# A change to a kernel

A Trainium2 kernel in raw Bass. Each change is traced through the code before it is run; then its result is given, and at the end why.

## The inputs

From the reference program:

~~~python
kernel_name = 'mk_prb_d1_jaxref_r8_b76f73'
~~~

The reference program's inputs, by name, type and shape:

~~~text
L0_attn_u: float32 [4, 512, 128]
L0_attn_W_in: float32 [128, 812]
L0_attn_W_out: float32 [256, 128]
L0_attn_dt_bias: float32 [4]
L0_attn_B_bias: float32 [4, 128]
L0_attn_C_bias: float32 [4, 128]
L0_attn_B_norm_w: float32 [128]
L0_attn_C_norm_w: float32 [128]
L0_attn_D: float32 [4]
L0_ffn_Wr: float32 [128, 16]
L0_ffn_br: float32 [16]
L0_ffn_W1: float32 [16, 128, 512]
L0_ffn_W3: float32 [16, 128, 512]
L0_ffn_W2: float32 [16, 512, 128]
L0_ffn_gamma: float32 [16, 128]
L0_ffn_beta: float32 [16, 128]
~~~

## The kernel

This version passes the check below. Parts that the changes do not touch are left out, as marked.

~~~python
import concourse.bass as bass
from concourse import mybir
from contextlib import ExitStack
def build(nc, A_u, A_Win, A_Wout, A_dtb, A_Bb, A_Cb, A_Bw, A_Cw, A_D, A_Wr, A_br, A_W1, A_W3, A_W2,
          A_gamma, A_beta, A_out):
    fp32, bf16, i32 = mybir.dt.float32, mybir.dt.bfloat16, mybir.dt.int32
    ALU = mybir.AluOpType
    ACT = mybir.ActivationFunctionType
    X = mybir.AxisListType.X
    P = 128
    NBATCH, SEQ, DM = A_u.shape
    NT = NBATCH * SEQ // P
    TB = SEQ // P
    T = NT * P
    NH, DS = A_Bb.shape
    DI = A_Wout.shape[0]
    HD = DI // NH
    NA = (A_Win.shape[1] - 2 * DI - 2 * DS - 3 * NH)
    NE, _, F = A_W1.shape
    FC = F // P
    TOPK = 2
    ZX, BC = 2 * DI, 2 * DS
    NARROW = 3 * NH + NA + NE
    WIDE = ZX + BC
    NB = (TOPK * T - NE) // P + NE
    LOADED = NB + 2
    NROWS = LOADED * P
    ROW = DM + 2
    HALF = 3
    SLOTS = 2 * HALF
    PAIRS = (NT - 2) // 2
    BEFORE = 2 + HALF
    assert NT % 2 == 0 and NA == 32
    assert BEFORE + SLOTS * PAIRS == NB
    PRE = 8640
    EPS = 1e-5
    A_FLOOR = 1e-4
    MAGIC = 1.5 * 2.0 ** 23
    INV_2PI = 0.15915494309189535
    TWO_PI = 6.2831845
    HALF_PI = 1.5707963267948966
    TINY = 1e-37
    NEG = -1e30
    rows_dram = nc.dram_tensor("rows_dram", [NROWS, ROW], fp32, kind="Internal").ap()
    res_dram = nc.dram_tensor("res_dram", [TOPK * T + NROWS, DM], fp32, kind="Internal").ap()
    ctx = ExitStack()
    with ctx:
        def sb(name, shape, dt=fp32):
            return ctx.enter_context(nc.sbuf_tensor(name, shape, dt))
        def sem(name):
            return ctx.enter_context(nc.semaphore(name))
        def sems(name, n):
            return [sem(f"{name}{j}") for j in range(n)]
        bank = [ctx.enter_context(nc.psum_tensor(f"bank{i}", [P, 512], fp32)) for i in range(8)]
        w_up = sb("w_up", [P, HALF, 2, F])
        w2 = sb("w2", [P, NE, FC, DM])
        w_in = sb("w_in", [P, WIDE + NARROW])
# ... lines 58 to 67 left out
        mhalf = sb("mhalf", [P, NT])
        half_pi = sb("half_pi", [P, 1])
        acc = sb("acc", [P, NT, DM])
# ... lines 71 to 84 left out
        xt_s = sb("xt_s", [P, P])
# ... lines 86 to 142 left out
        stats = scratch([P, NT, 6])
        mvx = scratch([P, NT, 2])
        vx = scratch([P, NT])
        rx = scratch([P, NT])
# ... lines 147 to 179 left out
        beta_e = scratch([P, DM])[0:NE]
        assert used[0] <= PRE, used[0]
        combT = sb("combT", [NE, 4, TB * P])
        x_in = sems("x_in", NBATCH)
# ... lines 184 to 187 left out
        var_ready, rstd_ready, xn_ready, xnT_psum, xnT_ready, nar_psum, nar_ready = (sem(n) for n in (
            "var_ready", "rstd_ready", "xn_ready", "xnT_psum", "xnT_ready", "nar_psum", "nar_ready"))
# ... lines 190 to 194 left out
        row_meta, sent, comb_ready, combT_psum, combT_ready, beta_psum, acc_ready, turns_cut = (sem(n) for n in (
            "row_meta", "sent", "comb_ready", "combT_psum", "combT_ready", "beta_psum", "acc_ready", "turns_cut"))
# ... lines 197 to 201 left out
                 " score_psum sd_ready x_ready xd_ready xs_ready gate_ready inter_psum intra_psum state_psum"
                 " state_dec state_ready y1_ready y2_ready y3_ready y_ready yT_psum yT_ready out_psum acc_done")
        s = {n: sem(n) for n in names.split()}
        fnames = ("blkT_psum blkT_ready h1_psum h3_psum gl_ready hm_ready y_psum"
                  " st_ready mv_ready ve_ready rstd_ready rw_ready yc_ready res_ready")
        f = {n: sem("f_" + n) for n in fnames.split()}
        blk_in, up_in, res_out = sems("f_blk_in", SLOTS), sems("f_up_in", SLOTS), sems("f_res_out", SLOTS)
        res_in = sems("res_in", 4)
        fin_a, fin_ready, out_done = (sem(n) for n in ("fin_a", "fin_ready", "out_done"))
        block = ctx.enter_context(nc.Block())
        def bc(ap, n, k):
            v = ap.unsqueeze(k + 1)
            shape = list(v.shape)
            shape[k + 1] = n
            return v.to_broadcast(shape)
        def num(blk_):
            j, i = blk_
            return SLOTS * i + (j + BEFORE)
        def cnt(blk_):
            j, i = blk_
            return SLOTS * i + (j + BEFORE + 1)
        def nth(blk_):
            j, i = blk_
            return i + 2 if j >= SLOTS - BEFORE else i + 1
        def shift_by(blk_, n):
            j, i = blk_
            return ((j + n) % SLOTS, i + (j + n) // SLOTS)
        def exists(blk_):
            n = num(blk_)
            return not isinstance(n, int) or 0 <= n < NB
        def loaded(blk_):
            n = num(blk_)
            return not isinstance(n, int) or 0 <= n < LOADED
        def again(eng, sem_, v):
            if not isinstance(v, int) or v > 0:
                eng.wait_ge(sem_, v)
        def weave(eng, iteration):
            iteration(0, [None] + [(SLOTS - BEFORE + j, -1) for j in range(BEFORE - HALF)])
            iteration(1, [(SLOTS - HALF + j, -1) for j in range(HALF)])
            with eng.Fori(0, PAIRS) as i:
                iteration(2 * i + 2, [(j, i) for j in range(HALF)])
                iteration(2 * i + 3, [(HALF + j, i) for j in range(HALF)])
            iteration(NT, [(j, PAIRS) for j in range(HALF)])
        def parts(t, blocks):
            first = not (isinstance(t, int) and t == NT)
            second = not (isinstance(t, int) and t == 0)
            return first, second, blocks + [None] * (HALF - len(blocks))
        def combT4(q):
            return combT[:, q, :]
        @block.sync
        def _(sp):
            x_v = A_u.rearrange("b (j p) d -> p (b j) d", p=P)
            for b in range(NBATCH):
                sp.dma_start(acc[:, b * TB:(b + 1) * TB, :], x_v[:, b * TB:(b + 1) * TB, :])\
                    .then_inc(x_in[b], 16)
            sp.dma_start(w_in[:, 0:WIDE + NARROW - NE], A_Win).then_inc(win_in, 16)
            sp.dma_start(w_in[:, WIDE + NARROW - NE:], A_Wr).then_inc(win_in, 16)
            sp.dma_start(w_out[:, :, :], A_Wout.rearrange("(c p) d -> p c d", p=P)).then_inc(small_in, 16)
            sp.dma_start(beta_e[:, :], A_beta).then_inc(small_in, 16)
            def spread(dst, src):
                sp.dma_start(dst, src.rearrange("(o n) -> o n", o=1).to_broadcast([P, src.shape[0]]))\
                    .then_inc(small_in, 16)
# ... lines 264 to 279 left out
            def load(blk_):
                b = num(blk_)
                sp.dma_start(blk[:, blk_[0], :], rows_dram[bass.ds(b * P, P), :]).then_inc(blk_in[blk_[0]], 16)
            def load_up(blk_):
                e = sp.value_load(blk_e[0:1, bass.ds(num(blk_), 1)], min_val=0, max_val=NE - 1)
                if exists(shift_by(blk_, -HALF)):
                    sp.wait_ge(f["h3_psum"], cnt(shift_by(blk_, -HALF)))
                for n, w in enumerate((A_W1, A_W3)):
                    sp.dma_start(w_up[:, blk_[0] % HALF, n, :], w[bass.ds(e, 1)].rearrange("o d f -> d (o f)"))\
                        .then_inc(up_in[blk_[0]], 16)
# ... lines 290 to 297 left out
            def refill(blk_):
                old = (blk_[0], blk_[1] - 1)
                sp.wait_ge(res_out[old[0]], 16 * nth(old))
                load(blk_)
                load_up(blk_)
# ... lines 303 to 308 left out
            for q in range(4):
                n = NT // 4
                if q == 0:
# ... lines 312 to 314 left out
                    sp.wait_ge(s["sd_ready"], NT)
                    sp.wait_ge(s["acc_done"], NT)
                for k in range(TOPK):
                    rv = res_dram[k * T:(k + 1) * T, :].rearrange("(t p) d -> p t d", p=P)
# ... lines 319 to 323 left out
            for q in range(4):
                n = NT // 4
                sp.wait_ge(fin_ready, q + 1)
                sp.dma_start(out_v[:, q * n:(q + 1) * n, :], acc[:, q * n:(q + 1) * n, :]).then_inc(out_done, 16)
            sp.wait_ge(out_done, 64)
        @block.gpsimd
        def _(pool):
# ... lines 331 to 336 left out
            g.iota(iota_e[:, :], [[1, NE]], base=0, channel_multiplier=0,
                   allow_small_or_imprecise_dtypes=True).then_inc(pool_step, 1)
            g.iota(iota_b[:, :], [[1, LOADED]], base=0, channel_multiplier=0,
                   allow_small_or_imprecise_dtypes=True).then_inc(pool_step, 1)
            pool.wait_ge(pool_step, 14)
            for m, cmp, fill, b0, cm, step in (
                    (ident, ALU.not_equal, 1.0, 0, 1, -1), (ident_h, ALU.not_equal, 1.0, 0, 1, -1),
                    (tri, ALU.is_ge, 0.0, 0, -1, 1), (tri_h, ALU.is_ge, 0.0, 0, -1, 1),
                    (low, ALU.is_gt, 0.0, 0, 1, -1), (shift, ALU.not_equal, 1.0, -1, 1, -1),
                    (wrap, ALU.not_equal, 1.0, P - 1, P, -1)):
                g.affine_select(out=m[:, :], in_=m[:, :], compare_op=cmp, fill=fill, base=b0,
                                pattern=[[step, P]], channel_multiplier=cm).then_inc(consts_set, 1)
            g.affine_select(out=neg_h[:, :, :], in_=neg_h[:, :, :], compare_op=ALU.is_gt, fill=NEG, base=0,
                            pattern=[[0, NH], [1, P]], channel_multiplier=-1).then_inc(consts_set, 1)
            pool.wait_ge(var_ready, 1)
            g.tensor_tensor(rx, vx, mhalf[:, :], ALU.pow).then_inc(rstd_ready, 1)
            g.memset(flat0, 0.0).then_inc(rows0_set, 1)
            pool.wait_ge(rows0_set, 1)
            g.iota(rows0[:, :, ROW - 1:ROW].bitcast(i32), [[P, LOADED], [1, 1]], base=TOPK * T,
                   channel_multiplier=1).then_inc(rows0_set, 1)
            g.iota(xrow[:, :, ROW - 1:ROW].bitcast(i32), [[P, NT], [1, 1]], base=0, channel_multiplier=1)\
                .then_inc(row_meta, 1)
            pool.wait_ge(row_meta, 2)
            pool.wait_ge(slots_ready, 1)
            pool.wait_ge(xn_ready, NT)
            pool.wait_ge(rows0_out, 16)
            for k in range(TOPK):
                if k:
                    pool.wait_ge(sent, 16 * NT)
                    g.tensor_copy(xrow[:, :, DM:DM + 1].rearrange("p t o -> p (t o)"), wtop[:, 1, :])\
                        .then_inc(row_meta, 1)
                    g.iota(xrow[:, :, ROW - 1:ROW].bitcast(i32), [[P, NT], [1, 1]], base=k * T,
                           channel_multiplier=1).then_inc(row_meta, 1)
                    pool.wait_ge(row_meta, 4)
                    pool.wait_ge(slots_ready, 2)
                for t in range(NT):
                    g.indirect_dma_start(out=rows_dram, in_=xrow[:, t, :], in_offset=None,
                                         out_offset=bass.IndirectOffsetOnAxis(ap=slots[:, k, t:t + 1], axis=0))\
                        .then_inc(sent, 16)
            def skip_x(u):
                pool.wait_ge(s["x_ready"], u + 1)
                again(pool, s["y3_ready"], u)
                g.tensor_tensor(xd_w[:, :, :], x_w[:, :, :], bc(dskip[:, :], HD, 1), ALU.mult)\
                    .then_inc(s["xd_ready"], 1)
            def rms_pow(t):
                pool.wait_ge(s["ms_ready"], t + 1)
                again(pool, s["bn_ready"], t)
                g.tensor_tensor(rms[:, :], ms[:, :], mhalf[:, 0:2], ALU.pow).then_inc(s["rms_ready"], 1)
            def bias_k(t):
                pool.wait_ge(s["bn_ready"], t + 1)
                again(pool, s["state_psum"], t)
                g.tensor_tensor(kq[:, 0], bc(bn_kq[:, 0, :], NH, 0), bias_kq[:, 0], ALU.add)\
                    .then_inc(s["k0_ready"], 1)
            def rot_sine(t):
                pool.wait_ge(s["k0_ready"], t + 1)
                pool.wait_ge(s["q0_ready"], t + 1)
                pool.wait_ge(s["trig_ready"], t + 1)
                again(pool, s["k_rot"], 2 * t)
                sn = bc(trig[:, 0, :, :], 2, 0)
                x1, x2 = kq[:, :, :, 0:NA], kq[:, :, :, NA:2 * NA]
                g.tensor_tensor(rot[:, 1], x2, sn, ALU.mult).then_inc(s["rot_pool"], 1)
                g.tensor_tensor(rot[:, 3], x1, sn, ALU.mult).then_inc(s["rot_pool"], 1)
            def finish(b):
                if not exists(b):
                    return
                pool.wait_ge(blk_in[b[0]], 16)
                pool.wait_ge(f["ve_ready"], cnt(b))
                again(pool, f["rw_ready"], num(b))
                g.tensor_tensor(rstd[:, :], mv[:, 1:2], mhalf[:, 0:1], ALU.pow).then_inc(f["rstd_ready"], 1)
                pool.wait_ge(f["rstd_ready"], cnt(b))
                again(pool, f["res_ready"], num(b))
                g.tensor_tensor(rw[:, :], rstd[:, :], blk[:, b[0], DM:DM + 1], ALU.mult).then_inc(f["rw_ready"], 1)
            def store(b):
                if not exists(b):
                    return
                pool.wait_ge(blk_in[b[0]], 16)
                pool.wait_ge(f["res_ready"], cnt(b))
                g.indirect_dma_start(out=res_dram, in_=res[:, b[0] % HALF, :], in_offset=None,
                                     out_offset=bass.IndirectOffsetOnAxis(
                                         ap=blk[:, b[0], ROW - 1:ROW].bitcast(i32), axis=0))\
                    .then_inc(res_out[b[0]], 16)
# ... lines 418 to 439 left out
        def _(pe):
# ... lines 441 to 478 left out
            W = NT * NH
            m(bank[2][:, 0:W], tri, a_v, start=True, stop=True)
            m(bank[2][:, W:2 * W], low, a_v, start=True, stop=True)
            m(bank[2][:, 2 * W:3 * W], ones, a_v, start=True, stop=True).then_inc(L_psum, 1)
            pe.wait_ge(bet_ready, 1)
            b4 = bet.rearrange("p (b j) h -> p b j h", j=TB)
            o4 = bank[3][:, 0:W].rearrange("p (b j h) -> p b j h", j=TB, h=NH)
            m(bank[3][:, 0:W], shift[:, :], bet.rearrange("p t h -> p (t h)"), start=True, stop=False)
            m(o4[:, :, 0:TB - 1, :], wrap[:, :], b4[:, :, 1:TB, :], start=False, stop=True).then_inc(betn_psum, 1)
            def sum_turns(b):
                pe.wait_ge(turns_ready, 1)
                if b >= 2:
                    pe.wait_ge(theta_ready, b - 1)
                v = turns[:, b * TB:(b + 1) * TB, :].rearrange("p j c -> p (j c)")
                q = tpre[:, b].rearrange("p j c -> p (j c)")
                m(bank[b % 2][:, :], tri, v, start=True, stop=False)
                m(bank[b % 2][:, P:], ones, q, start=False, stop=True).then_inc(theta_psum, 1)
            def sum_decays(t):
                out = bank[4 + t % 4]
                if t >= 4:
                    pe.wait_ge(decay_ready, NH * (t - 3))
                for h in range(NH):
                    m(out[:, h * P:(h + 1) * P], adt[:, t, h:h + 1].to_broadcast([P, P]), tri,
                      start=(h == 0), stop=False)
                m(out[:, :], ident_h[:, :], neg_h[:, :, :].rearrange("p h i -> p (h i)"),
                  start=False, stop=True).then_inc(arm_psum, 1)
            for t in range(NT):
                sum_decays(t)
                if t < NBATCH:
                    sum_turns(t)
            pe.wait_ge(theta_ready, NBATCH)
            pe.wait_ge(lnw_ready, 1)
            pe.wait_ge(decay_ready, NH * NT)
            def sum_betas(q):
                pe.wait_ge(combT_ready, q + 1)
                if q >= 2:
                    pe.wait_ge(acc_ready, q - 1)
                for c in range(TB):
                    m(bank[4 + q % 2][:, c * DM:(c + 1) * DM], combT4(q)[:, c * P:(c + 1) * P], beta_e[:, :],
                      start=True, stop=True).then_inc(beta_psum, 1)
            def project(t):
                pe.wait_ge(s["xt_ready"], t + 1)
                again(pe, s["yT_ready"], t - 1)
                again(pe, s["state_ready"], t - 1)
                m(bank[1][:, 0:BC], xt_s[:, :], w_in[:, ZX:WIDE], start=True, stop=True).then_inc(s["bc_psum"], 1)
                again(pe, s["x_ready"], t)
                again(pe, s["xs_ready"], t)
                m(bank[0][:, :], xt_s[:, :], w_in[:, 0:ZX], start=True, stop=True).then_inc(s["zx_psum"], 1)
            def turn_kq(t):
                pe.wait_ge(s["k_rot"], 2 * (t + 1))
                again(pe, s["sd_ready"], t)
                for h in range(NH):
                    last = nc.tensor.transpose(bank[2][:, h * P:(h + 1) * P], kq[:, 0, h, :], ident[:, :])
                last.then_inc(s["kT_psum"], 1)
                again(pe, s["y2_ready"], t)
                for h in range(NH):
                    last = nc.tensor.transpose(bank[3][:, h * P:(h + 1) * P], kq[:, 1, h, :], ident[:, :])
                last.then_inc(s["qT_psum"], 1)
            def state_product(t):
                pe.wait_ge(s["xs_ready"], t + 1)
                again(pe, s["state_ready"], t)
                again(pe, s["yT_ready"], t)
                for h in range(NH):
                    last = m(bank[1][:, DI + h * HD:DI + (h + 1) * HD], kq[:, 0, h, :], xs_w[:, h, :],
                             start=True, stop=True)
                last.then_inc(s["state_psum"], 1)
            def scores(u):
                pe.wait_ge(s["kT_ready"], u + 1)
                pe.wait_ge(s["qT_ready"], u + 1)
                for h in range(NH):
                    last = m(bank[2][:, h * P:(h + 1) * P], kqT[:, 0, h * P:(h + 1) * P],
                             kqT[:, 1, h * P:(h + 1) * P], start=True, stop=True)
                last.then_inc(s["score_psum"], 1)
            def inter(u):
                again(pe, s["state_ready"], u)
                again(pe, s["acc_done"], u)
                for h in range(NH):
                    last = m(bank[3][:, DI + h * HD:DI + (h + 1) * HD], kqT[:, 1, h * P:(h + 1) * P],
                             state[:, h, :], start=True, stop=True)
                last.then_inc(s["inter_psum"], 1)
            def intra(u):
                pe.wait_ge(s["sd_ready"], u + 1)
                pe.wait_ge(s["x_ready"], u + 1)
                for h in range(NH):
                    last = m(bank[3][:, h * HD:(h + 1) * HD], sd[:, h, :], x_w[:, h, :], start=True, stop=True)
                last.then_inc(s["intra_psum"], 1)
            def turn_y(u):
                pe.wait_ge(s["y_ready"], u + 1)
                if not isinstance(u, int) or u + 1 < NT:
                    pe.wait_ge(s["state_ready"], u + 1)
                for c in range(2):
                    last = nc.tensor.transpose(
                        bank[1][:, c * P:(c + 1) * P],
                        ysum[:, :, :].rearrange("p h d -> p (h d)")[:, c * P:(c + 1) * P], ident[:, :])
                last.then_inc(s["yT_psum"], 1)
            def project_out(u):
                pe.wait_ge(s["yT_ready"], u + 1)
                if not isinstance(u, int) or u + 1 < NT:
                    pe.wait_ge(s["qT_ready"], u + 2)
                for c in range(2):
                    last = m(bank[3][:, 0:DM], yT[:, c * P:(c + 1) * P], w_out[:, c, :],
                             start=(c == 0), stop=(c == 1))
                last.then_inc(s["out_psum"], 1)
            def turn_block(b):
                if loaded(b):
                    pe.wait_ge(blk_in[b[0]], 16 * nth(b))
                    again(pe, f["blkT_ready"], num(b))
                    nc.tensor.transpose(bank[6][:, 0:P], blk[:, b[0], 0:DM], ident[:, :])\
                        .then_inc(f["blkT_psum"], 1)
            def expert_of(b):
                return pe.value_load(blk_e[0:1, bass.ds(num(b), 1)], min_val=0, max_val=NE - 1)
            def up(b, n, out, done):
                for c in range(FC):
                    last = m(bank[out][:, c * P:(c + 1) * P], w_up[:, b[0] % HALF, n, c * P:(c + 1) * P],
                             blkT[:, b[0] % 2, :], start=True, stop=True)
                last.then_inc(f[done], 1)
            def rise(b):
                if exists(b):
                    pe.wait_ge(f["blkT_ready"], cnt(b))
                    pe.wait_ge(up_in[b[0]], 32 * nth(b))
                    again(pe, f["gl_ready"], num(b))
                    up(b, 0, 4, "h1_psum")
                    again(pe, f["hm_ready"], num(b))
                    up(b, 1, 5, "h3_psum")
            def down(b, e):
                if not exists(b):
                    return
                pe.wait_ge(f["hm_ready"], cnt(b))
                again(pe, f["yc_ready"], num(b))
                w = w2[:, bass.ds(e, 1), :, :].rearrange("p o c d -> p (o c) d")
                for c in range(FC):
                    last = m(bank[7][:, 0:DM], hm[:, b[0] % 2, c * P:(c + 1) * P], w[:, c, :],
                             start=(c == 0), stop=(c == FC - 1))
                last.then_inc(f["y_psum"], 1)
            def begin(b):
                turn_block(b)
                turn_block(shift_by(b, 1))
                pe.wait_ge(blk_e_ready, 1)
                pe.wait_ge(w2_in, 16 * 4)
            def iteration(t, blocks):
                first, second, (b0, b1, b2) = parts(t, blocks)
                begins, ends_ = isinstance(t, int) and t == 0, isinstance(t, int) and t == NT
                ep = shift_by(b0, -1) if b0 else None
                ep = ep and (ep, expert_of(ep))
                if first:
                    project(t)
                if b0:
                    rise(b0)
                if second:
                    scores(t - 1)
                if b0:
                    down(*ep)
                    turn_block(shift_by(b0, 2))
                if begins:
                    begin(b1)
                e0 = expert_of(b0) if b0 and exists(b0) else None
                if second:
                    inter(t - 1)
                if b1:
                    rise(b1)
                if second:
                    intra(t - 1)
                if b1:
                    down(shift_by(b1, -1), e0)
                    turn_block(shift_by(b1, 2))
                e1 = expert_of(b1) if b1 and exists(b1) else None
                if first:
                    turn_kq(t)
                if b2:
                    rise(b2)
                if second:
                    turn_y(t - 1)
                if b2:
                    down(shift_by(b2, -1), e1)
                    turn_block(shift_by(b2, 2))
                if first:
                    state_product(t)
                if second:
                    project_out(t - 1)
                if ends_:
                    for q in range(NBATCH):
                        sum_betas(q)
            weave(pe, iteration)
        @block.scalar
        def _(act):
            a = nc.scalar.activation
            nc.scalar.preload_act_table_set("natural_log_exp_and_others")
            for b in range(NBATCH):
                act.wait_ge(xnT_psum, TB * (b + 1))
                a(xnT[:, b * SEQ:(b + 1) * SEQ], bank[b][:, :], ACT.Copy).then_inc(xnT_ready, 1)
            per = NT // 2
# ... lines 670 to 678 left out
            for q in range(NBATCH):
                act.wait_ge(combT_psum, TB * (q + 1))
                a(combT4(q), bank[q % 2][0:NE, :], ACT.Copy).then_inc(combT_ready, 1)
            act.wait_ge(l_in, 1)
            a(sp_l, sp_u, ACT.Ln).then_inc(l_out, 1)
# ... lines 684 to 695 left out
            def sines(t):
                act.wait_ge(consts_set, 8)
                act.wait_ge(s["ang_ready"], t + 1)
                again(act, s["k_rot"], 2 * t)
                again(act, s["rot_pool"], 2 * t)
                a(trig[:, 0, :, :].rearrange("p h n -> p (h n)"), theta[:, bass.ds(t, 1), :].rearrange("p o c -> p (o c)"),
                  ACT.Sin, scale=TWO_PI)
                a(trig[:, 1, :, :].rearrange("p h n -> p (h n)"), ang[:, :], ACT.Sin, scale=-TWO_PI,
                  bias=half_pi[:, 0:1]).then_inc(s["trig_ready"], 1)
            def squares(t):
                act.wait_ge(s["bc_psum"], t + 1)
                again(act, s["k_rot"], 2 * t)
                for n in range(2):
                    a(flat_rot[:, n * DS:(n + 1) * DS], bank[1][:, n * DS:(n + 1) * DS], ACT.Square,
                      accum_out=ms[:, n:n + 1]).then_inc(s["sq_done"], 1)
            def out_kq(t):
                act.wait_ge(s["kT_psum"], t + 1)
                a(kqT[:, 0, :], bank[2][:, :], ACT.Copy).then_inc(s["kT_ready"], 1)
                act.wait_ge(s["qT_psum"], t + 1)
                a(kqT[:, 1, :], bank[3][:, :], ACT.Copy).then_inc(s["qT_ready"], 1)
            def gates(t):
                act.wait_ge(s["zx_psum"], t + 1)
                act.wait_ge(s["xs_ready"], t + 1)
                again(act, s["y_ready"], t)
                a(gate[:, :], bank[0][:, 0:DI], ACT.Silu).then_inc(s["gate_ready"], 1)
                again(act, s["intra_psum"], t)
                again(act, s["xd_ready"], t)
                a(x_w[:, :, :].rearrange("p h d -> p (h d)"), bank[0][:, DI:2 * DI], ACT.Copy)\
                    .then_inc(s["x_ready"], 1)
            def out_y(u):
                act.wait_ge(s["yT_psum"], u + 1)
                again(act, s["out_psum"], u)
                a(yT[:, :], bank[1][:, 0:DI], ACT.Copy).then_inc(s["yT_ready"], 1)
            def out_block(b):
                if loaded(b):
                    act.wait_ge(f["blkT_psum"], cnt(b))
                    a(blkT[:, b[0] % 2, :], bank[6][:, 0:P], ACT.Copy).then_inc(f["blkT_ready"], 1)
            def silu(b):
                if exists(b):
                    act.wait_ge(f["h1_psum"], cnt(b))
                    again(act, f["hm_ready"], num(b))
                    a(gl, bank[4][:, :], ACT.Silu).then_inc(f["gl_ready"], 1)
            def scale_y(b):
                if exists(b):
                    old = shift_by(b, -HALF)
                    act.wait_ge(f["rw_ready"], cnt(b))
                    act.wait_ge(f["yc_ready"], cnt(b))
                    if exists(old):
                        act.wait_ge(res_out[old[0]], 16 * nth(old))
                    a(res[:, b[0] % HALF, :], yc[:, :], ACT.Copy, scale=rw[:, 0:1]).then_inc(f["res_ready"], 1)
            def iteration(t, blocks):
# ... lines 747 to 754 left out
                        out_block(shift_by(b, 1))
                        silu(b)
                        scale_y(shift_by(b, -2))
                if b2:
                    out_block(shift_by(b2, 1))
                if first:
                    out_kq(t)
                if b2:
                    silu(b2)
                if second:
                    out_y(t - 1)
                if first:
                    gates(t)
                if b2:
                    scale_y(shift_by(b2, -2))
            weave(act, iteration)
        @block.vector
        def _(dve):
            v = nc.vector
            tt, ts, stt = v.tensor_tensor, v.tensor_scalar, v.scalar_tensor_tensor
            n = [0]
            def link(ins):
                n[0] += 1
                ins.then_inc(dve_step, 1)
                dve.wait_ge(dve_step, n[0])
            v.memset(state[:, :, :], 0.0)
            v.memset(zer, 0.0)
            for t in range(NT):
                if t % TB == 0:
                    dve.wait_ge(x_in[t // TB], 16)
                last = v.bn_stats(stats[:, t, :], acc[:, t, :])
            link(last)
            for t in range(NT):
                last = v.bn_aggr(mvx[:, t, :], stats[:, t, :])
            link(last)
            ts(vx, mvx[:, :, 1], EPS, None, ALU.add).then_inc(var_ready, 1)
            dve.wait_ge(rstd_ready, 1)
            for t in range(NT):
                ts(xrow[:, t, 0:DM], acc[:, t, :], mvx[:, t, 0:1], rx[:, t:t + 1], ALU.subtract, ALU.mult)\
                    .then_inc(xn_ready, 1)
            dve.wait_ge(small_in, 16 * 9)
            dve.wait_ge(nar_ready, 2)
            link(tt(lg, nar[:, :, NARROW - NE:], bc(br[:, :], NT, 0), ALU.add))
            link(v.tensor_reduce(m1, lg, X, ALU.max))
            def pick_top(src, mx, onehot):
                link(tt(rt, src, bc(mx, NE, 1), ALU.is_equal))
                link(stt(sc1, rt, -float(NE), bc(iota_e[:, :], NT, 0), ALU.mult, ALU.add))
                link(v.tensor_reduce(posb[:, 0, :], sc1, X, ALU.min))
                link(tt(onehot, sc1, bc(posb[:, 0, :], NE, 1), ALU.is_equal))
# ... lines 804 to 816 left out
            link(tt(wtop[:, 1, :], wtop[:, 0, :], e2, ALU.mult))
            v.tensor_copy(xrow[:, :, DM:DM + 1].rearrange("p t o -> p (t o)"), wtop[:, 0, :]).then_inc(row_meta, 1)
            dve.wait_ge(pos_psum, 1)
            link(ts(cnt_b, bank[1][:, 0:NE], 1.0 / P, (P - 1) / P - (P - 1) / (2.0 * P), ALU.mult, ALU.add))
# ... lines 821 to 830 left out
            link(v.tensor_reduce(blkf, cmpb, X, ALU.add))
            ts(blk_e[:, :], blkf, float(NE - 1), None, ALU.min).then_inc(blk_e_ready, 1)
            link(tt(comb, oh1, bc(wtop[:, 0, :], NE, 1), ALU.mult))
            link(tt(pick, oh2, bc(wtop[:, 1, :], NE, 1), ALU.mult))
# ... lines 835 to 838 left out
            link(ts(sp_u, sp_e, 1.0, None, ALU.add))
            ts(sp_x, sp_u, 1.0, None, ALU.subtract).then_inc(l_in, 1)
            dve.wait_ge(l_in, 1)
            link(tt(sp_e, sp_e, sp_x, ALU.subtract))
# ... lines 843 to 869 left out
            link(tt(coefG, own[:, :, :], g_t, ALU.add))
            ts(g_t, coefG, TINY, None, ALU.max).then_inc(g_ready, 1)
            dve.wait_ge(L_exp, 1)
            link(tt(wstate[:, :, :], coefG, eL[:, 1], ALU.mult))
# ... lines 874 to 880 left out
            def diagonal(t):
                dve.wait_ge(decay_ready, NH * (t + 1))
                for h in range(NH):
                    d_h = decay[:, t, h * P:(h + 1) * P]
                    stt(d_h, ident[:, :], own[:, t, h:h + 1], d_h, ALU.mult, ALU.add).then_inc(decay_done, 1)
            def cut_turns(b):
                dve.wait_ge(theta_psum, b + 1)
                again(dve, theta_ready, b)
                ts(cut_, bank[b % 2][:, :], MAGIC, -MAGIC, ALU.add, ALU.add).then_inc(turns_cut, 1)
                dve.wait_ge(turns_cut, b + 1)
                tt(theta[:, b * TB:(b + 1) * TB, :].rearrange("p j c -> p (j c)"), bank[b % 2][:, :], cut_,
                   ALU.subtract).then_inc(theta_ready, 1)
            def add_betas(q):
                dve.wait_ge(beta_psum, TB * (q + 1))
                a4 = acc[:, q * TB:(q + 1) * TB, :].rearrange("p t d -> p (t d)")
                tt(a4, a4, bank[4 + q % 2][:, :], ALU.add).then_inc(acc_ready, 1)
            for t in range(NT):
                if t < NBATCH:
                    cut_turns(t)
                diagonal(t)
            def at(tile, t, k=None):
                x = tile[:, bass.ds(t, 1), :] if k is None else tile[:, k, bass.ds(t, 1), :]
                return x.rearrange("p o h -> p (o h)")
            def token(t):
                again(dve, s["zx_psum"], t)
                ts(xt_s[:, :], xnT[:, bass.ds(t * P, P)], 1.0, None, ALU.mult).then_inc(s["xt_ready"], 1)
                again(dve, s["trig_ready"], t)
                th = theta[:, bass.ds(t, 1), :].rearrange("p o c -> p (o c)")
                stt(ang[:, :], th, -1.0, th, ALU.mult, ALU.max).then_inc(s["ang_ready"], 1)
            def mean_square(t):
                dve.wait_ge(s["sq_done"], 2 * (t + 1))
                again(dve, s["rms_ready"], t)
                ts(ms[:, :], ms[:, :], 1.0 / DS, EPS, ALU.mult, ALU.add).then_inc(s["ms_ready"], 1)
            def weigh(t):
                dve.wait_ge(s["zx_psum"], t + 1)
                again(dve, s["state_psum"], t)
                tt(xs_w[:, :, :], bank[0][:, DI:2 * DI].rearrange("p (h d) -> p h d", d=HD),
                   bc(at(wstate, t), HD, 1), ALU.mult).then_inc(s["xs_ready"], 1)
            def norm_kq(t):
                dve.wait_ge(s["rms_ready"], t + 1)
                for q in range(2):
                    last = stt(bn_kq[:, q, :], bank[1][:, q * DS:(q + 1) * DS], rms[:, q:q + 1], nw_kq[:, q, :],
                               ALU.mult, ALU.mult)
                last.then_inc(s["bn_ready"], 1)
                dve.wait_ge(s["bn_ready"], t + 1)
                again(dve, s["state_psum"], t)
                tt(kq[:, 1], bc(bn_kq[:, 1, :], NH, 0), bias_kq[:, 1], ALU.add).then_inc(s["q0_ready"], 1)
            def rot_cosine(t):
                dve.wait_ge(s["k0_ready"], t + 1)
                dve.wait_ge(s["q0_ready"], t + 1)
                dve.wait_ge(s["trig_ready"], t + 1)
                cs = bc(trig[:, 1, :, :], 2, 0)
                x1, x2 = kq[:, :, :, 0:NA], kq[:, :, :, NA:2 * NA]
                tt(rot[:, 0], x1, cs, ALU.mult).then_inc(s["rot_dve"], 1)
                tt(rot[:, 2], x2, cs, ALU.mult).then_inc(s["rot_dve"], 1)
            def rotate(t):
                dve.wait_ge(s["rot_dve"], 2 * (t + 1))
                dve.wait_ge(s["rot_pool"], 2 * (t + 1))
                x1, x2 = kq[:, :, :, 0:NA], kq[:, :, :, NA:2 * NA]
                tt(x1, rot[:, 0], rot[:, 1], ALU.subtract).then_inc(s["k_rot"], 1)
                tt(x2, rot[:, 2], rot[:, 3], ALU.add).then_inc(s["k_rot"], 1)
            def mask(u):
                dve.wait_ge(decay_done, NH * NT)
                dve.wait_ge(s["score_psum"], u + 1)
                if not isinstance(u, int) or u + 1 < NT:
                    dve.wait_ge(s["k0_ready"], u + 2)
                    dve.wait_ge(s["q0_ready"], u + 2)
                tt(sd[:, :, :].rearrange("p h i -> p (h i)"), bank[2][:, :],
                   decay[:, bass.ds(u, 1), :].rearrange("p o c -> p (o c)"), ALU.mult).then_inc(s["sd_ready"], 1)
            def from_state(u):
                dve.wait_ge(s["inter_psum"], u + 1)
                dve.wait_ge(s["intra_psum"], u + 1)
                again(dve, s["yT_psum"], u)
                tt(ysum[:, :, :], bank[3][:, DI:2 * DI].rearrange("p (h d) -> p h d", d=HD),
                   bc(at(eL, u, 0), HD, 1), ALU.mult).then_inc(s["y1_ready"], 1)
            def fade(u):
                dve.wait_ge(s["inter_psum"], u + 1)
                tt(state[:, :, :], state[:, :, :], bc(at(eL, u, 2), HD, 1), ALU.mult).then_inc(s["state_dec"], 1)
            def carry(u):
                dve.wait_ge(s["state_psum"], u + 1)
                dve.wait_ge(s["state_dec"], u + 1)
                tt(state[:, :, :], state[:, :, :], bank[1][:, DI:2 * DI].rearrange("p (h d) -> p h d", d=HD), ALU.add)\
                    .then_inc(s["state_ready"], 1)
            def join(u):
                dve.wait_ge(s["intra_psum"], u + 1)
                dve.wait_ge(s["y1_ready"], u + 1)
                tt(ysum[:, :, :], ysum[:, :, :], bank[3][:, 0:DI].rearrange("p (h d) -> p h d", d=HD), ALU.add)\
                    .then_inc(s["y2_ready"], 1)
            def gate_y(u):
                dve.wait_ge(s["y2_ready"], u + 1)
                dve.wait_ge(s["xd_ready"], u + 1)
                tt(ysum[:, :, :], ysum[:, :, :], xd_w[:, :, :], ALU.add).then_inc(s["y3_ready"], 1)
                dve.wait_ge(s["y3_ready"], u + 1)
                dve.wait_ge(s["gate_ready"], u + 1)
                tt(ysum[:, :, :].rearrange("p h d -> p (h d)"), ysum[:, :, :].rearrange("p h d -> p (h d)"),
                   gate[:, :], ALU.mult).then_inc(s["y_ready"], 1)
            def add_out(u):
                dve.wait_ge(s["out_psum"], u + 1)
                o = acc[:, bass.ds(u, 1), :].rearrange("p o d -> p (o d)")
                tt(o, o, bank[3][:, 0:DM], ALU.add).then_inc(s["acc_done"], 1)
            def product(b):
                if not exists(b):
                    return
                dve.wait_ge(f["h3_psum"], cnt(b))
                dve.wait_ge(f["gl_ready"], cnt(b))
                if exists(shift_by(b, -2)):
                    dve.wait_ge(f["y_psum"], cnt(shift_by(b, -2)))
                tt(hm[:, b[0] % 2, :], gl, bank[5][:, :], ALU.mult).then_inc(f["hm_ready"], 1)
            def norm_y(b):
                if not exists(b):
                    return
                e = dve.value_load(blk_e[0:1, bass.ds(num(b), 1)], min_val=0, max_val=NE - 1)
                dve.wait_ge(f["y_psum"], cnt(b))
                v.bn_stats(st6[:, :], bank[7][:, 0:DM]).then_inc(f["st_ready"], 1)
                dve.wait_ge(gam_in, 16)
                dve.wait_ge(f["st_ready"], cnt(b))
                again(dve, f["rstd_ready"], num(b))
                v.bn_aggr(mv[:, :], st6[:, :]).then_inc(f["mv_ready"], 1)
                dve.wait_ge(f["mv_ready"], cnt(b))
                ts(mv[:, 1:2], mv[:, 1:2], EPS, None, ALU.add).then_inc(f["ve_ready"], 1)
                again(dve, f["res_ready"], num(b))
                stt(yc[:, :], bank[7][:, 0:DM], mv[:, 0:1], gam[:, bass.ds(e, 1), :].rearrange("p o d -> p (o d)"),
                    ALU.subtract, ALU.mult).then_inc(f["yc_ready"], 1)
            def iteration(t, blocks):
                first, second, (b0, b1, b2) = parts(t, blocks)
                if isinstance(t, int) and t == 1:
                    dve.wait_ge(blk_e_ready, 1)
                    dve.wait_ge(gam_in, 16)
                if first:
                    token(t)
                if b0:
                    norm_y(shift_by(b0, -2))
                if not isinstance(t, int) or t >= 2:
                    add_out(t - 2)
                if first:
                    mean_square(t)
                    weigh(t)
                    norm_kq(t)
                if b0:
                    product(b0)
                if second:
                    mask(t - 1)
                if b1:
                    norm_y(shift_by(b1, -2))
                if first:
                    rot_cosine(t)
                if second and first:
                    fade(t - 1)
                if first:
                    rotate(t)
                if second:
                    from_state(t - 1)
                    join(t - 1)
                if b1:
                    product(b1)
                if second:
                    gate_y(t - 1)
                if second and first:
                    carry(t - 1)
                if b2:
                    norm_y(shift_by(b2, -2))
                    product(b2)
            weave(dve, iteration)
            add_out(NT - 1)
            for q in range(NBATCH):
                add_betas(q)
            q4 = NT // 4
            flat = acc[:, :, :].rearrange("p t d -> p (t d)")
            d = decay[:, :, :].rearrange("p t c -> p (t c)")
            dve.wait_ge(s["acc_done"], NT)
            for q in range(4):
                dve.wait_ge(res_in[q], 16 * TOPK)
                c = q * q4 * DM
                w = q4 * DM
                tt(flat[:, c:c + w], flat[:, c:c + w], d[:, c:c + w], ALU.add).then_inc(fin_a, 1)
                dve.wait_ge(fin_a, q + 1)
                tt(flat[:, c:c + w], flat[:, c:c + w], d[:, T + c:T + c + w], ALU.add).then_inc(fin_ready, 1)
_INS = ['L0_attn_u', 'L0_attn_W_in', 'L0_attn_W_out', 'L0_attn_dt_bias', 'L0_attn_B_bias', 'L0_attn_C_bias',
        'L0_attn_B_norm_w', 'L0_attn_C_norm_w', 'L0_attn_D', 'L0_ffn_Wr', 'L0_ffn_br', 'L0_ffn_W1', 'L0_ffn_W3',
        'L0_ffn_W2', 'L0_ffn_gamma', 'L0_ffn_beta']
def kernel(**inputs):
# ... lines 1062 to 1067 left out
    for name in _INS:
        a = _np.ascontiguousarray(inputs[name])
        arrays[f"in_{name}_dram"] = a
        args.append(nc.dram_tensor(f"in_{name}_dram", a.shape, _mybir.dt.from_np(a.dtype), kind="ExternalInput").ap())
    u = inputs['L0_attn_u']
    out = nc.dram_tensor("out_0_dram", tuple(u.shape), _mybir.dt.float32, kind="ExternalOutput").ap()
# ... lines 1074 to 1077 left out
~~~

## The check

Each version is built for the chip and then run in the instruction-level simulator with its race detector on. The run must end, and the outputs must be finite and agree with the reference within bounds. A version can fail by a data race, a semaphore race, a deadlock, NaN or inf, wrong values, a read of memory that it has not written, or a refusal by the build. The simulator fills memory that was never written with NaN and refuses most reads of bytes that still belong to an earlier tile.

## Change 1, to the kernel above

~~~diff
--- before.py
+++ after.py
@@ -208,6 +208,7 @@
         blk_in, up_in, res_out = sems("f_blk_in", SLOTS), sems("f_up_in", SLOTS), sems("f_res_out", SLOTS)
         res_in = sems("res_in", 4)
         fin_a, fin_ready, out_done = (sem(n) for n in ("fin_a", "fin_ready", "out_done"))
+        SPARE = (4, 5, 0, 6)
         block = ctx.enter_context(nc.Block())
         def bc(ap, n, k):
             v = ap.unsqueeze(k + 1)
@@ -348,8 +349,10 @@
                                 pattern=[[step, P]], channel_multiplier=cm).then_inc(consts_set, 1)
             g.affine_select(out=neg_h[:, :, :], in_=neg_h[:, :, :], compare_op=ALU.is_gt, fill=NEG, base=0,
                             pattern=[[0, NH], [1, P]], channel_multiplier=-1).then_inc(consts_set, 1)
-            pool.wait_ge(var_ready, 1)
-            g.tensor_tensor(rx, vx, mhalf[:, :], ALU.pow).then_inc(rstd_ready, 1)
+            for b in range(NBATCH):
+                c = slice(b * TB, (b + 1) * TB)
+                pool.wait_ge(var_ready, b + 1)
+                g.tensor_tensor(rx[:, c], vx[:, c], mhalf[:, c], ALU.pow).then_inc(rstd_ready, 1)
             g.memset(flat0, 0.0).then_inc(rows0_set, 1)
             pool.wait_ge(rows0_set, 1)
             g.iota(rows0[:, :, ROW - 1:ROW].bitcast(i32), [[P, LOADED], [1, 1]], base=TOPK * T,
@@ -504,26 +507,25 @@
                   start=False, stop=True).then_inc(arm_psum, 1)
             for t in range(NT):
                 sum_decays(t)
-                if t < NBATCH:
-                    sum_turns(t)
+                if t % 2 and 3 <= t < 3 + 2 * NBATCH:
+                    sum_turns((t - 3) // 2)
             pe.wait_ge(theta_ready, NBATCH)
             pe.wait_ge(lnw_ready, 1)
             pe.wait_ge(decay_ready, NH * NT)
             def sum_betas(q):
                 pe.wait_ge(combT_ready, q + 1)
-                if q >= 2:
-                    pe.wait_ge(acc_ready, q - 1)
                 for c in range(TB):
-                    m(bank[4 + q % 2][:, c * DM:(c + 1) * DM], combT4(q)[:, c * P:(c + 1) * P], beta_e[:, :],
+                    m(bank[SPARE[q]][:, c * DM:(c + 1) * DM], combT4(q)[:, c * P:(c + 1) * P], beta_e[:, :],
                       start=True, stop=True).then_inc(beta_psum, 1)
-            def project(t):
+            def project_zx(t):
                 pe.wait_ge(s["xt_ready"], t + 1)
+                again(pe, s["x_ready"], t)
+                again(pe, s["xs_ready"], t)
+                m(bank[0][:, :], xt_s[:, :], w_in[:, 0:ZX], start=True, stop=True).then_inc(s["zx_psum"], 1)
+            def project_bc(t):
                 again(pe, s["yT_ready"], t - 1)
                 again(pe, s["state_ready"], t - 1)
                 m(bank[1][:, 0:BC], xt_s[:, :], w_in[:, ZX:WIDE], start=True, stop=True).then_inc(s["bc_psum"], 1)
-                again(pe, s["x_ready"], t)
-                again(pe, s["xs_ready"], t)
-                m(bank[0][:, :], xt_s[:, :], w_in[:, 0:ZX], start=True, stop=True).then_inc(s["zx_psum"], 1)
             def turn_kq(t):
                 pe.wait_ge(s["k_rot"], 2 * (t + 1))
                 again(pe, s["sd_ready"], t)
@@ -537,7 +539,6 @@
             def state_product(t):
                 pe.wait_ge(s["xs_ready"], t + 1)
                 again(pe, s["state_ready"], t)
-                again(pe, s["yT_ready"], t)
                 for h in range(NH):
                     last = m(bank[1][:, DI + h * HD:DI + (h + 1) * HD], kq[:, 0, h, :], xs_w[:, h, :],
                              start=True, stop=True)
@@ -621,14 +622,20 @@
                 ep = shift_by(b0, -1) if b0 else None
                 ep = ep and (ep, expert_of(ep))
                 if first:
-                    project(t)
+                    project_zx(t)
+                if not isinstance(t, int) or t >= 2:
+                    project_out(t - 2)
+                if first:
+                    project_bc(t)
                 if b0:
                     rise(b0)
-                if second:
+                if second and first:
                     scores(t - 1)
                 if b0:
                     down(*ep)
                     turn_block(shift_by(b0, 2))
+                if second and not first:
+                    scores(t - 1)
                 if begins:
                     begin(b1)
                 e0 = expert_of(b0) if b0 and exists(b0) else None
@@ -646,18 +653,20 @@
                     turn_kq(t)
                 if b2:
                     rise(b2)
-                if second:
-                    turn_y(t - 1)
                 if b2:
                     down(shift_by(b2, -1), e1)
                     turn_block(shift_by(b2, 2))
                 if first:
                     state_product(t)
+                if ends_:
+                    sum_betas(0)
+                    sum_betas(1)
                 if second:
+                    turn_y(t - 1)
+                if ends_:
                     project_out(t - 1)
-                if ends_:
-                    for q in range(NBATCH):
-                        sum_betas(q)
+                    sum_betas(2)
+                    sum_betas(3)
             weave(pe, iteration)
         @block.scalar
         def _(act):
@@ -761,12 +770,12 @@
                     out_kq(t)
                 if b2:
                     silu(b2)
-                if second:
-                    out_y(t - 1)
                 if first:
                     gates(t)
                 if b2:
                     scale_y(shift_by(b2, -2))
+                if second:
+                    out_y(t - 1)
             weave(act, iteration)
         @block.vector
         def _(dve):
@@ -779,17 +788,20 @@
                 dve.wait_ge(dve_step, n[0])
             v.memset(state[:, :, :], 0.0)
             v.memset(zer, 0.0)
+            def of(b):
+                return slice(b * TB, (b + 1) * TB)
+            for b in range(NBATCH):
+                dve.wait_ge(x_in[b], 16)
+                for t in range(b * TB, (b + 1) * TB):
+                    last = v.bn_stats(stats[:, t, :], acc[:, t, :])
+                link(last)
+                for t in range(b * TB, (b + 1) * TB):
+                    last = v.bn_aggr(mvx[:, t, :], stats[:, t, :])
+                link(last)
+                ts(vx[:, of(b)], mvx[:, of(b), 1], EPS, None, ALU.add).then_inc(var_ready, 1)
             for t in range(NT):
                 if t % TB == 0:
-                    dve.wait_ge(x_in[t // TB], 16)
-                last = v.bn_stats(stats[:, t, :], acc[:, t, :])
-            link(last)
-            for t in range(NT):
-                last = v.bn_aggr(mvx[:, t, :], stats[:, t, :])
-            link(last)
-            ts(vx, mvx[:, :, 1], EPS, None, ALU.add).then_inc(var_ready, 1)
-            dve.wait_ge(rstd_ready, 1)
-            for t in range(NT):
+                    dve.wait_ge(rstd_ready, t // TB + 1)
                 ts(xrow[:, t, 0:DM], acc[:, t, :], mvx[:, t, 0:1], rx[:, t:t + 1], ALU.subtract, ALU.mult)\
                     .then_inc(xn_ready, 1)
             dve.wait_ge(small_in, 16 * 9)
@@ -893,11 +905,11 @@
             def add_betas(q):
                 dve.wait_ge(beta_psum, TB * (q + 1))
                 a4 = acc[:, q * TB:(q + 1) * TB, :].rearrange("p t d -> p (t d)")
-                tt(a4, a4, bank[4 + q % 2][:, :], ALU.add).then_inc(acc_ready, 1)
+                tt(a4, a4, bank[SPARE[q]][:, :], ALU.add).then_inc(acc_ready, 1)
             for t in range(NT):
-                if t < NBATCH:
-                    cut_turns(t)
                 diagonal(t)
+                if t % 2 and 3 <= t < 3 + 2 * NBATCH:
+                    cut_turns((t - 3) // 2)
             def at(tile, t, k=None):
                 x = tile[:, bass.ds(t, 1), :] if k is None else tile[:, k, bass.ds(t, 1), :]
                 return x.rearrange("p o h -> p (o h)")
@@ -1013,8 +1025,8 @@
                 if not isinstance(t, int) or t >= 2:
                     add_out(t - 2)
                 if first:
+                    weigh(t)
                     mean_square(t)
-                    weigh(t)
                     norm_kq(t)
                 if b0:
                     product(b0)
@@ -1033,12 +1045,13 @@
                     join(t - 1)
                 if b1:
                     product(b1)
+                if b2:
+                    norm_y(shift_by(b2, -2))
                 if second:
                     gate_y(t - 1)
                 if second and first:
                     carry(t - 1)
                 if b2:
-                    norm_y(shift_by(b2, -2))
                     product(b2)
             weave(dve, iteration)
             add_out(NT - 1)
~~~

### Trace

1. The diff in order.
 - `SPARE = (4, 5, 0, 6)` names banks for the beta products.
 - Pool: `rx` is computed in `NBATCH` column slices, with `var_ready` and `rstd_ready` per batch.
 - PE: `sum_turns` moves to odd t from 3, on banks 0/1. `sum_betas` loses its `acc_ready` wait.
 - PE: `project` splits into zx (bank 0), then bc (bank 1). `state_product` loses its `yT_ready` wait.
 - PE iteration: `project_out(t-2)` (bank 3) sits near the start, `turn_y` follows `state_product`, and scores and betas are rearranged at the end.
 - ACT: `out_y` moves to the end of the iteration.
 - DVE: statistics per batch, `add_betas` banks, `cut_turns` positions, `weigh` before `mean_square`, `norm_y(b2-2)` before `gate_y`.

2. Sizes. `WIDE` and the bank slices agree with DI = DS = 256/128, DM = 128, TB = 4. `BEFORE + 6*PAIRS == NB` holds for NT = 16, PAIRS = 7, NE = 16, NB = 47, so NBATCH = 4 and LOADED = 49. `SPARE` has the right length.

3. Prologue statistics. For b = 0, DVE waits `x_in[0]`; `bn_stats`, `bn_aggr` and the add are separated by `link`, so each same-engine read has a semaphore. Pool waits `var_ready` b+1 and reads only `vx[:, c]`. The `xrow` loop waits `rstd_ready` 1 at t = 0, 2 at t = 4, 4 at t = 12, covering the `rx` columns read. `mhalf` precedes through `pool_step`. Pool reads no PSUM here, and the operand shapes are [P,4]. `flat0` is still set after the last pow.

4. Turns. The condition `t % 2 and 3 <= t < 11` gives b = 0,1,2,3 at t = 3,5,7,9 on both engines. `sum_turns(2)` at PE t = 7 waits `theta_ready` 1, set by `cut_turns(0)` after `diagonal(3)`. That needs `decay_ready` 4*NH, whose arms were issued at t = 0..3. `sum_turns(3)` waits 2, from after `diagonal(5)`. Neither wait closes a cycle. `sum_decays(1..3)` now run ahead of the `turns_ready` wait: could banks 5 to 7 still be in use? `bet_ready` is waited first, and DVE passed `nar_ready` 2 early on. The earlier bank use itself is left out, as is any SP load that might reuse the scratch under `turns`; nothing printed shows a clash.

5. Does theta reach its readers? `token(12)` reads batch 3. It first waits `zx_psum` 12, and PE waited `theta_ready` 4 before any projection. Batches 0 to 2 are covered by `again(dve, theta_ready, b)` at b = 3. The first write of banks 0 and 1 by the projections is behind the same PE wait.

6. With zx before bc, `token(t)` waits only `zx_psum` t, which no longer covers the bc matmul of t-1 reading `xt_s`. Is that a race? Before `token(t)`, DVE ran `mean_square(t-1)`, waiting `sq_done` 2t. ACT sets that after `bc_psum` t. At t = 1 that is `sq_done` 2 after `bc_psum` 1. The overwrite is ordered.

7. Bank 0. zx(t) waits `x_ready` t and `xs_ready` t, covering both readers. `weigh(t)` needs `zx_psum` t+1 and `state_psum` t, and gates wait `xs_ready` t+1, so ACT and DVE do not meet there. `weigh` does not depend on `mean_square`.

8. Bank 3, middle trip t = 6. `project_out(4)` waits `yT_ready` 5 and `qT_ready` 6, so the copy of q from iteration 5 is finished. `turn_y(4)` had waited `y_ready` 5, so `from_state(4)` and `join(4)` are done. `inter(5)` waits `acc_done` 5, which is `add_out(4)`; DVE reaches that in iteration 6 after `token(6)` and `norm_y(b0-2)`. The latter needs `res_ready` from `scale_y(b0-3)`, which ACT issues in iteration 5 before `out_y(4)`. No cycle. At t = 0 and 1 nothing is issued; at t = 16 `project_out(14)` runs at the top and 15 at the end, so each index appears once.

9. Bank 1. `project_bc(t)` waits `yT_ready` t-1, the copy of `turn_y(t-2)` from the previous iteration. `state_product(t)` lost `yT_ready` t, but `turn_y(t-1)` is now behind it and the older copy was already waited. It waits `state_ready` t, so `carry(t-1)` has read its half. `norm_kq(t)` has read the k/q half because `turn_kq` waited `k_rot` 2(t+1). `turn_y(t-1)` then overwrites columns 0:256, leaving the state half's data intact; on the zero region, the Trainium skill's PSUM page says only bits are cleared.

10. Could `carry(t)`, waiting `state_psum` t+1 and `state_dec` t+1, read bank 1 during `turn_y(t-1)` or `out_y(t-1)`? DVE reaches it in iteration t+1 after `norm_kq(t+1)`, which rests on `bc_psum` t+2, and that matmul waited `yT_ready` t. The collision is excluded. In the last iteration there is no carry.

11. ACT order. `out_y(t-1)` waits `yT_psum` t and `out_psum` t-1, the latter issued in the same PE iteration near the top. `gates(t)` needs `y_ready` t, `intra_psum` t and `xd_ready` t, none needing `out_y(t-1)`. `norm_y(b0)` before `gate_y(t-1)` needs `y_psum` from PE's b1 stage and `res_ready` from ACT's b1 stage, both before the moved items. Pool's own iteration order is left out; no printed cycle arises. `yT` and `ysum` reuse is guarded by `out_psum` and `yT_psum`.

12. Final betas at t = 16. b0 is number 47, which does not exist. `down` of block 46 waits `hm_ready` 47, so `product(46)` and `silu(46)` have read banks 5 and 4. Bank 0: `intra(15)` waited `x_ready` 16. Bank 6: `turn_block` number 48 was issued in iteration 15, and its copy `out_block(48)` runs in ACT's b0 stage at t = 16. No direct `blkT_ready` 49 wait remains on PE. However `sum_betas(3)` follows `project_out(15)`, which waits `yT_ready` 16, from `out_y(15)`, now the last ACT item. ACT is strict FIFO per the Trainium skill's TensorE page, so bank 6 is read by then.

13. Each q owns its bank, so dropping `acc_ready` leaves no overwrite. `add_betas(q)` waits `TB*(q+1)` and reads `SPARE[q]` while PE writes another bank. Moving `scores(15)` after `down` and `turn_block` is harmless: `down(46)` needs `norm_y(45)`, DVE's first work at t = 16, and `mask(15)` comes later.

14. Forecast: a pass. The riskiest access is `sum_betas(3)` into bank 6, closed by `pe.wait_ge(s["yT_ready"], u + 1)` with `out_y` at the end of ACT's iteration. What remains open is the left-out scratch layout and prologue loads around the later `sum_turns`.

Verdict before the run: it passes the check (chance of passing: 87 in 100).

### Result

The version failed with a data race.

~~~text
RaceCondition: Single-core race (core 0)
READ(acc) without proper synchronization with prior op WRITE(acc) which is DVE instruction #749, but this READ is only synchronized with DVE instructions through #748.
Prior Instruction I-3258 : DVE TensorTensor wait:S[out_psum]>=16 out=[dt.float32@acc_set+1920:[[2048, 128], [1, 128]]] in=[dt.float32@acc_set+1920:[[2048, 128], [1, 128]], dt.float32@bank3_set:[[512, 128], [1, 128]]] op=AluOpType.add  update:S[acc_done]++1
Current Instruction I-3266 : DVE TensorTensor wait:S[beta_psum]>=16 out=[dt.float32@acc_set+1536:[[2048, 128], [1, 512]]] in=[dt.float32@acc_set+1536:[[2048, 128], [1, 512]], dt.float32@bank6_set:[[512, 128], [1, 512]]] op=AluOpType.add  update:S[acc_ready]++1
~~~

## Trying a fix

The prior write, I-3258, is `add_out(15)` on `acc` columns 1920 to 2047, waiting `out_psum` 16. The reader, I-3266, is `add_betas(3)` on columns 1536 to 2047, waiting only `beta_psum` 16. DVE is ordered through #748; the write is #749. Before, `sum_betas(2)` and `sum_betas(3)` waited `acc_ready` 1 and 2, increments that follow `add_out(15)` on DVE. Dropping `pe.wait_ge(acc_ready, q - 1)` removed that proof; separate banks protect only PSUM. The repair needs `acc_done` NT before the beta adds. A DVE wait leaves PE's overlap alone. The same lost proof ordered `add_betas(0)` before the final `fin_a` add on the same columns; no printed wait replaces it. Waiting `acc_ready` NBATCH there covers all four, whatever the left-out SP lines hold.

~~~diff
--- before.py
+++ after.py
@@ -1056,4 +1056,5 @@
             weave(dve, iteration)
             add_out(NT - 1)
+            dve.wait_ge(s["acc_done"], NT)
             for q in range(NBATCH):
                 add_betas(q)
@@ -1061,5 +1062,5 @@
             flat = acc[:, :, :].rearrange("p t d -> p (t d)")
             d = decay[:, :, :].rearrange("p t c -> p (t c)")
-            dve.wait_ge(s["acc_done"], NT)
+            dve.wait_ge(acc_ready, NBATCH)
             for q in range(4):
                 dve.wait_ge(res_in[q], 16 * TOPK)
~~~

`add_out` reaches `acc_done` 16 without needing a beta result, and the four beta adds raise `acc_ready` to 4 before its wait, so neither wait closes a cycle. Together they order both same-engine reads of `acc`. Later final adds inherit order through `fin_a`. Bank 0 and bank 6 reuse appears covered by `x_ready`, `xs_ready` and `yT_ready`. The remaining risk is an unprinted use of `acc_ready` or a later hidden race; a pass is likely. Chance of passing: 92 in 100.

The patched version passed the check.

The run confirms that the patch cures the fault for the check; it was not run on a chip. It keeps the separate banks and PE's freedom from `acc_ready`, but makes `add_betas(0)` to `add_betas(2)` also wait until `add_out(15)` has completed, though only q = 3 reads its columns; DVE's program order already put it ahead of them. The forecast's "without needing a beta result" holds for the data only: PE issues `sum_betas(0)` and `sum_betas(1)` before `project_out(15)`, so `acc_done` 16 comes after their matmuls. Those wait only for `combT_ready`, so no cycle follows. No run tested the `acc_ready` wait alone.

## Why change 1 failed

The rule, as the message applies it to DVE: an earlier write on the same engine counts as ordered only once a wait or an explicit drain covers it. The deleted PE wait used to carry that order back to DVE through `beta_psum`.

The Trainium skill's VectorE page calls same-engine read-after-write unsafe, but measured that one intervening DVE operation removes the stale read. Three `add_betas` stand between here: a measurement, not a guarantee.

On a chip. Only the checker objects to this; by the code and the pages no harm to the result on a chip follows (not run).

The trace in hindsight. Step 13 went wrong: "Each q owns its bank, so dropping `acc_ready` leaves no overwrite." It assumed the wait guarded only the PSUM bank. It never asked who last wrote the other operand of `tt(a4, a4, bank[SPARE[q]][:, :], ALU.add)`. The `add_out(NT - 1)` printed just before the loop answers that for q = 3, while `inter(u)` waits `acc_done` only up to 15.

The trace also never visited the tail. There `acc_done` NT covers `add_out` but not `add_betas`, so in the failing version the first final add had no printed cover.

The recounts of block numbers in step 12, `sq_done` in step 6 and `yT_ready` in step 9 hold.

To carry over. When a cross-engine wait is deleted, check every buffer that the signalling instruction, or an earlier one on its engine, reads or writes, since that round trip may have been the only thing ordering two operations on one engine.
